# A separate issue order for the first pipeline steps of the GNN phase on the Scalar, Vector and Tensor engines, with step bodies factored into helpers

A Trainium2 kernel in raw Bass, reviewed for correctness before it was run.

## The reference

~~~python
import numpy as np
import jax
import jax.numpy as jnp
def _softmax(x, axis=-1):
    return jax.nn.softmax(x, axis=axis)
def _gelu(x):
    return jax.nn.gelu(x, approximate=True)
def _silu(x):
    return jax.nn.silu(x)
def _sigmoid(x):
    return jax.nn.sigmoid(x)
def _layernorm(x, axis=-1, eps=1e-05):
    m = jnp.mean(x, axis=axis, keepdims=True)
    v = jnp.var(x, axis=axis, keepdims=True)
    return (x - m) / jnp.sqrt(v + eps)
def _scatter_add(tgt, idx, src, axis=0):
    return tgt.at[idx].add(src)
def _segment_sum(src, seg, n):
    return jax.ops.segment_sum(src, seg, n)
kernel_name = 'mk_adj_ffn_d1_adj_r2_10da6a'
def setup_inputs(seed: int=0):
    np.random.seed(seed)
    _w = jnp.asarray
    def _rec_inputs():
        import jax
        import jax.numpy as jnp
        _gk = jax.random.key(seed)
        x = -0.0002928 + 1 * jax.random.normal(jax.random.fold_in(_gk, 1), (128, 64, 128), jnp.float32)
        _a = jax.random.bernoulli(jax.random.fold_in(_gk, 2), 0.125, (64, 64))
        _a = jnp.logical_or(_a, jnp.swapaxes(_a, -1, -2))
        _a = jnp.logical_or(_a, jnp.eye(64, dtype=bool))
        adj = _a.astype(jnp.int32)
        return (x, adj)
    x, adj = _rec_inputs()
    def _L0_gnn_setup():
        import jax, jax.numpy as jnp
        import numpy as np
        ALPHA = 0.2
        key = jax.random.key(seed)
        k1, k2, k3, k4 = jax.random.split(key, 4)
        B, N, Din, Dout = (8, 1024, 128, 128)
        h = jax.random.normal(k1, (B, N, Din), dtype=jnp.float32)
        adj = jax.random.randint(k2, (N, N), 0, 2, dtype=jnp.int32)
        w_bound = float(np.sqrt(6.0 / (Din + Dout)))
        a_bound = float(np.sqrt(6.0 / (2 * Dout + 1)))
        W = jax.random.uniform(k3, (Din, Dout), dtype=jnp.float32, minval=-w_bound, maxval=w_bound)
        a = jax.random.uniform(k4, (2 * Dout, 1), dtype=jnp.float32, minval=-a_bound, maxval=a_bound)
        return {'h': h, 'adj': adj, 'W': W, 'a': a}
    _L0_gnn_all = _L0_gnn_setup()
    _L0_gnn_in = {k: v for k, v in _L0_gnn_all.items() if k in ('W', 'a')}
    del _L0_gnn_all
    def _L0_ffn_setup():
        import jax, jax.numpy as jnp
        import numpy as np
        B, S, D, H, E, K = (8, 4096, 128, 512, 8, 2)
        key = jax.random.key(seed)
        ks = jax.random.split(key, 7)
        s_in = 1.0 / np.sqrt(D)
        s_hid = 1.0 / np.sqrt(H)
        return {'x': jax.random.normal(ks[0], (B, S, D), dtype=jnp.float32), 'Wg': jax.random.uniform(ks[1], (E, D), jnp.float32, -s_in, s_in), 'bg': jax.random.uniform(ks[2], (E,), jnp.float32, -s_in, s_in), 'W1': jax.random.uniform(ks[3], (E, H, D), jnp.float32, -s_in, s_in), 'b1': jax.random.uniform(ks[4], (E, H), jnp.float32, -s_in, s_in), 'W2': jax.random.uniform(ks[5], (E, D, H), jnp.float32, -s_hid, s_hid), 'b2': jax.random.uniform(ks[6], (E, D), jnp.float32, -s_hid, s_hid)}
    _L0_ffn_all = _L0_ffn_setup()
    _L0_ffn_in = {k: v for k, v in _L0_ffn_all.items() if k in ('Wg', 'bg', 'W1', 'b1', 'W2', 'b2')}
    del _L0_ffn_all
    return {'x': x, 'adj': adj, 'L0_gnn_W': _L0_gnn_in['W'], 'L0_gnn_a': _L0_gnn_in['a'], 'L0_ffn_Wg': _L0_ffn_in['Wg'], 'L0_ffn_bg': _L0_ffn_in['bg'], 'L0_ffn_W1': _L0_ffn_in['W1'], 'L0_ffn_b1': _L0_ffn_in['b1'], 'L0_ffn_W2': _L0_ffn_in['W2'], 'L0_ffn_b2': _L0_ffn_in['b2']}
def reference(x, adj, L0_gnn_W, L0_gnn_a, L0_ffn_Wg, L0_ffn_bg, L0_ffn_W1, L0_ffn_b1, L0_ffn_W2, L0_ffn_b2):
    import jax
    import jax.numpy as jnp
    def _L0_gnn_ref(h, adj, W, a):
        import jax, jax.numpy as jnp
        import numpy as np
        ALPHA = 0.2
        Wh = jnp.matmul(h, W)
        D = W.shape[1]
        e_src = jnp.matmul(Wh, a[:D])
        e_dst = jnp.matmul(Wh, a[D:])
        e = e_src + jnp.swapaxes(e_dst, 1, 2)
        e = jnp.where(e > 0, e, ALPHA * e)
        mask = (adj > 0)[None, :, :]
        e = jnp.where(mask, e, -jnp.inf)
        alpha_w = jax.nn.softmax(e, axis=-1)
        h_prime = jnp.matmul(alpha_w, Wh)
        return jax.nn.elu(h_prime)
    def _L0_ffn_ref(x, Wg, bg, W1, b1, W2, b2):
        import jax, jax.numpy as jnp
        import numpy as np
        B, S, D, H, E, K = (8, 4096, 128, 512, 8, 2)
        gate_scores = jnp.einsum('bsd,ed->bse', x, Wg) + bg
        topk_scores, topk_idx = jax.lax.top_k(gate_scores, K)
        topk_probs = jax.nn.softmax(topk_scores, axis=-1)
        combine = jnp.sum(topk_probs[..., None] * jax.nn.one_hot(topk_idx, E, dtype=x.dtype), axis=-2)
        out = jnp.zeros_like(x)
        for e in range(E):
            h = jax.nn.relu(jnp.einsum('bsd,hd->bsh', x, W1[e]) + b1[e])
            y = jnp.einsum('bsh,dh->bsd', h, W2[e]) + b2[e]
            out = out + combine[..., e:e + 1] * y
        return out
    x = x + _L0_gnn_ref(_layernorm(x, axis=-1), adj, L0_gnn_W, L0_gnn_a)
    x = x + _L0_ffn_ref(_layernorm(x, axis=-1), L0_ffn_Wg, L0_ffn_bg, L0_ffn_W1, L0_ffn_b1, L0_ffn_W2, L0_ffn_b2)
    return x
_drawn_inputs = setup_inputs
def setup_inputs(seed=0):
    import zlib
    import numpy as np
    out = dict(_drawn_inputs(seed))
    spreads = {}
    factors = {'L0_ffn_b1': 4.006, 'L0_ffn_b2': 3.186}
    for name, (base, spread) in spreads.items():
        noise = np.random.default_rng([zlib.crc32(name.encode()), seed]).standard_normal(out[name].shape)
        drawn = base * np.exp(spread * noise) if base else spread * noise
        out[name] = jnp.asarray(drawn.astype(out[name].dtype))
    for name, factor in factors.items():
        out[name] = (out[name] * factor).astype(out[name].dtype)
    return out
~~~

## The kernel before

This version passed the check below.

Parts that the change does not touch are left out, as marked.

~~~python
import concourse.bass as bass
from concourse import mybir
from contextlib import ExitStack
F32 = mybir.dt.float32
F32R = mybir.dt.float32r
BF16 = mybir.dt.bfloat16
I32 = mybir.dt.int32
U32 = mybir.dt.uint32
ALU = mybir.AluOpType
ACT = mybir.ActivationFunctionType
AX = mybir.AxisListType.X
P = 128
NODES = 64
TOKENS = 128 * NODES
D = 128
H = 512
E = 8
SUB = 4
GROUP = SUB * P
GROUPS = TOKENS // GROUP
HC = H // P
WEIGHT, ID = D, D + 1
ROW = D + 2
CAP = TOKENS + GROUP
EPS = 1e-5
SLOPE = 0.2
AHEAD = 4
BATCHES = [slice(0, 1), slice(1, AHEAD)]
BATCH = AHEAD - 1
FULL = TOKENS // GROUP
BUFS = 4
QUADS = 7
POOL_SUMS = 4
PE_SUMS = 7
PE_FIRST = 4
WARM_START, WARM_FIRST = 10, 8
FILL_STEP, FILL_NORM = 3, 8
SURE = 4
SURE_BLOCKS = 2 * SURE
SURE_GROUPS = 11
MOST_BLOCKS = TOKENS * 2 // GROUP + 2 * E
STAGES = 5
MASKED = -1e30
META = 4
LEAD = 2
FIRST = 1
HIGH, LOW = 14, 15
LOOP = 10
C_IDENT = 0
C_BEFORE = C_IDENT + P
C_EXPERT = C_BEFORE + P
C_BASE = C_EXPERT + 2 * SUB * E
C_TOKEN = C_BASE + SUB * E
C_PAD = C_TOKEN + 2 * SUB
C_FULL = C_PAD + SUB
C_END = C_FULL + FULL
def shape_constants(np):
    c = np.zeros((P, C_END), np.float32)
    c[:, C_IDENT:C_IDENT + P] = np.eye(P)
    c[:, C_BEFORE:C_BEFORE + P] = np.triu(np.ones((P, P)), 1)
    c[:, C_EXPERT:C_BASE] = np.tile(np.arange(E), 2 * SUB)
    c[:, C_BASE:C_TOKEN] = np.tile(np.arange(E) * CAP, SUB)
# ... lines 63 to 68 left out
def gnn_moe_kernel(nc, x, adj, w, wt, a, wg_t, bg, w1_t, b1_t, w2_t, b2_t, consts, out):
    ctx = ExitStack()
    with ctx:
        def sb(name, shape, dt=F32):
            return ctx.enter_context(nc.sbuf_tensor(name, shape, dt))
        def sem(name):
            return ctx.enter_context(nc.semaphore(name))
        slots = nc.dram_tensor("expert_slots", [E * CAP + LEAD * GROUP, ROW], F32, kind="Internal").ap()
        moe_rows = nc.dram_tensor("moe_rows", [2 * TOKENS + 2 * GROUP, D], F32, kind="Internal").ap()
# ... lines 78 to 184 left out
        bank = [ctx.enter_context(nc.psum_tensor(f"bank{n}", [P, 512], F32)) for n in range(8)]
# ... lines 186 to 346 left out
        def _(sp):
# ... lines 348 to 358 left out
            with sp.Fori(1, GROUPS // 2) as m:
                for q in range(2):
                    sp.wait_ge(x_in[q], 16 * m)
                    sp.dma_start(x_all[:, bass.ds(2 * m + q, 1), :, :],
                                 x_groups[bass.ds(2 * m + q, 1)].rearrange("g p s d -> p g s d")).then_inc(x_in[q], 16)
            sp.dma_start(w1_raw[:, :, :], w1_t).then_inc(c_w1, 16)
            sp.dma_start(w2_raw[:, :, :, :], w2_t).then_inc(c_w2, 16)
# ... lines 366 to 396 left out
            for e in range(E - 1):
                bounds.append(block_bound(sp, e))
                sp.wait_ge(pads_out, 16 * max(e + 1, 2))
                with sp.Fori(bounds[e], bounds[e + 1]) as i:
                    row = nc.s_assert_within((i - bounds[e]) * GROUP + rest_row(e), rest_row(e), (e + 1) * CAP - GROUP,
# ... lines 402 to 420 left out
        def _(pool):
# ... lines 422 to 428 left out
            for q in range(2):
                pool.wait_ge(x_in[q], 16 * (GROUPS // 2))
            for i in range(SURE_BLOCKS):
                nc.gpsimd.dma_start(slots[sure_row(i):sure_row(i) + GROUP, :].rearrange("(p s) r -> p s r", s=SUB),
                                    pad_rows[:, i // 2 % 2, :, :]).then_inc(sure_out, 16)
            pool.wait_ge(sure_out, 16 * SURE_BLOCKS)
            def step(t, groups, q, m):
                gr = groups[4]
                if gr is not None:
                    pool.wait_ge(slot_ok, gr + 1)
                    pool.wait_ge(rowx_ok, 32 * (gr + 1))
                    pool.sem_inc(stood, 1)
                    for k in range(2):
# ... lines 442 to 483 left out
        def _(act):
            nc.scalar.preload_act_table_set("natural_log_exp_and_others")
            act.wait_ge(c_cst, 16)
            nc.scalar.copy(act_scratch[:, :], cst[:, 0:1]).then_inc(yb_ok, FIRST)
            def high_halves(e):
                act.wait_ge(c_w1, 16)
# ... lines 490 to 492 left out
                nc.scalar.copy(w2_hi[:, bass.ds(e, 1), :, :].rearrange("p e c d -> p (e c d)"),
                               w2_raw[:, bass.ds(e, 1), :, :].rearrange("p e c d -> p (e c d)")).then_inc(hi_ok, 1)
            act.wait_ge(wa_ps, 1)
            nc.scalar.copy(w_a[:, :, :], ps_setup[:, 0:2 * P].rearrange("p (k j) -> p k j", k=2)).then_inc(wa_ok, 1)
            def first_root(b):
                n = BATCHES[b].stop - BATCHES[b].start
                act.wait_ge(var1_ok, b + 1)
                if b > 0:
                    act.wait_ge(rstd1_ok, b)
                nc.scalar.activation(log_v[:, 0:n, :], var1[:, BATCHES[b], :], ACT.Ln).then_inc(log1_ok, 1)
                act.wait_ge(log1_ok, b + 1)
                nc.scalar.activation(root[:, 0:n, :], log_v[:, 0:n, :], ACT.Exp, scale=-0.5).then_inc(root1_ok, 1)
            def gap_exp(gl):
                act.wait_ge(gap_ok, gl + 1)
                nc.scalar.activation(gap_e[:, :], gap[:, :], ACT.Exp).then_inc(gape_ok, 1)
            def softmax_exp(g1):
                act.wait_ge(neg_ok, g1 + 1)
                if later(g1):
                    act.wait_ge(prob_ps, g1)
                for j in range(SUB):
                    nc.scalar.activation(prob[:, j, :], score[:, j, :], ACT.Exp, bias=neg_max[:, j:j + 1],
                                         accum_out=psum_row[:, j:j + 1]).then_inc(exp_ok, 1)
            def turned_prob(g1):
                act.wait_ge(prob_ps, g1 + 1)
                if later(g1):
                    act.wait_ge(av_ps, g1)
                nc.scalar.copy(prob_t[:, :, :], tiles(ps_tp)).then_inc(prob_t_ok, 1)
            def second_root(gx):
                act.wait_ge(var2_ok, gx + 1)
                n = norms(gx)
                nc.scalar.activation(log2_v[:, 0:n, :], var2[:, 0:n, :], ACT.Ln).then_inc(log2_ok, 1)
                act.wait_ge(log2_ok, gx + 1)
                nc.scalar.activation(root2[:, 0:n, :], log2_v[:, 0:n, :], ACT.Exp, scale=-0.5).then_inc(root2_ok, 1)
            def elu_relu(g1):
                act.wait_ge(av_ps, g1 + 1)
                act.wait_ge(inv_ok, g1 + 1)
                if later(g1):
                    act.wait_ge(u_ok, g1)
                for j in range(SUB):
                    last = nc.scalar.activation(hrelu[:, j, :], tiles(ps_av)[:, j, :], ACT.Relu, scale=inv_sum[:, j:j + 1])
                last.then_inc(hrelu_ok, 1)
            def elu_exp(g1):
                for j in range(SUB):
                    last = nc.scalar.activation(hexp[:, j, :], tiles(ps_av)[:, j, :], ACT.Exp, scale=inv_sum[:, j:j + 1])
                last.then_inc(hexp_ok, 1)
            def second_norm(gx, q):
                act.wait_ge(shift_ok, gx + 1)
                if later(gx - 1):
                    act.wait_ge(rowx_ok, 32 * (gx - 1))
                for j in range(SUB):
                    nc.scalar.activation(xn2[q][:, j, :], x_all[:, bass.ds(gx, 1), j, :].rearrange("p g d -> p (g d)"), ACT.Identity, bias=shift[:, j:j + 1],
                                         scale=rstds[:, bass.ds(gx, 1), 0, j]).then_inc(xn2_ok, 1)
            def turned_norm(gx):
                act.wait_ge(xn2_ps, gx + 1)
                if later(gx):
                    act.wait_ge(gate_ps, gx)
                nc.scalar.copy(xn2_t[:, :], ps_t3[:, :]).then_inc(xn2_t_ok, 1)
            def step(t, groups, q, m):
                g0, g1, gx, gl, _ = groups
                if isinstance(t, int) and t == 0:
                    first_root(0)
                if g1 is not None:
                    softmax_exp(g1)
                if isinstance(t, int) and 0 <= t - HIGH < 2:
                    high_halves(t - HIGH)
                if g1 is not None:
                    turned_prob(g1)
                if gx is not None:
                    second_root(gx)
                if g0 is not None:
                    act.wait_ge(xn1_ps, g0 + 1)
                    if later(g0):
                        act.wait_ge(wh_ps, g0)
                    nc.scalar.copy(xn1_t[:, :], ps_t1[:, :]).then_inc(xn1_t_ok, 1)
                if gl is not None:
                    gap_exp(gl)
                if g1 is not None:
                    elu_relu(g1)
                    elu_exp(g1)
                if g0 is not None:
                    act.wait_ge(z_ps, g0 + 1)
                    if later(g0):
                        act.wait_ge(score_ok, g0)
                    nc.scalar.copy(z[:, :, :], tiles(ps_z)).then_inc(z_ok, 1)
                if gx is not None:
                    second_norm(gx, q)
                if g0 is not None:
                    act.wait_ge(wh_ps, g0 + 1)
                    nc.scalar.copy(wh[:, :, :], tiles(ps_wh)).then_inc(wh_ok, 1)
                if gx is not None:
                    turned_norm(gx)
                if isinstance(t, int) and t + 1 < len(BATCHES):
                    first_root(t + 1)
            def round_x(i):
                act.wait_ge(xs_ps, i + FIRST + 1)
                nc.scalar.copy(xh[:, :], ps_x[:, :]).then_inc(xh_ok, 1)
            def hidden(i, e, c):
                act.wait_ge(h_ps, HC * i + (c + 1))
                nc.scalar.activation(hr[c], ps_h[c][:, :], ACT.Relu, bias=b1_sb[:, e, c:c + 1]
                                     ).then_inc(r_ok, 1)
                if c % 2:
                    nc.scalar.activation(hh[:, c, :], ps_h[c][:, :], ACT.Relu, bias=b1_sb[:, e, c:c + 1]
                                         ).then_inc(hh_odd_ok, 1)
            def result(i, e):
                act.wait_ge(y_ps, i + 1)
                nc.scalar.activation(yb[:, :], ps_y[:, :], ACT.Identity, bias=b2_sb[:, e:e + 1]
                                     ).then_inc(yb_ok, 1)
            def drain():
                last = GROUPS - 1
                softmax_exp(last)
                turned_prob(last)
                second_root(last - 1)
                gap_exp(last - 2)
# ... lines 606 to 669 left out
            for g in range(GROUPS):
                act.wait_ge(final_ok, g + 1)
                act.dma_start(out_groups[g], x_all[:, g, :, :]).then_inc(out_ok, 16)
            act.wait_ge(out_ok, 16 * GROUPS)
        @block.vector
        def _(dve):
# ... lines 676 to 697 left out
            for t in range(SUB):
                last = nc.vector.tensor_scalar(mask_b[:, t, :], adj_i[:, :], 0, MASKED, ALU.is_le, ALU.mult)
            last.then_inc(mask_ok, 1)
            def first_stats(b):
                for g in range(BATCHES[b].start, BATCHES[b].stop):
                    dve.wait_ge(x_in[g % 2], 16 * (g // 2 + 1))
                    for j in range(SUB):
                        last = nc.vector.bn_stats(bn1[:, g - BATCHES[b].start, j, :], x_all[:, g, j, :])
# ... lines 706 to 711 left out
                dve.wait_ge(aggr1_ok, b + 1)
                nc.vector.tensor_scalar(var1[:, BATCHES[b], :], mv1[:, BATCHES[b], :, 1], EPS, None, ALU.add).then_inc(var1_ok, 1)
            def first_rstd(b):
                n = BATCHES[b].stop - BATCHES[b].start
                dve.wait_ge(root1_ok, b + 1)
                nc.vector.tensor_tensor(square[:, 0:n, :], root[:, 0:n, :], root[:, 0:n, :], ALU.mult).then_inc(square1_ok, 1)
                dve.wait_ge(square1_ok, 2 * b + 1)
                nc.vector.scalar_tensor_tensor(square[:, 0:n, :], square[:, 0:n, :], -0.5, var1[:, BATCHES[b], :], ALU.mult, ALU.mult
                                               ).then_inc(square1_ok, 1)
                dve.wait_ge(square1_ok, 2 * b + 2)
                nc.vector.scalar_tensor_tensor(rstd1[:, BATCHES[b], :], square[:, 0:n, :], 1.5, root[:, 0:n, :], ALU.add, ALU.mult
                                               ).then_inc(rstd1_ok, 1)
            def add_counts(gr):
                of_floor = isinstance(gr, int) and gr == SURE_GROUPS - 1
                dve.wait_ge(rank_ps, gr + 1)
                dve.wait_ge(base_ok, gr + 1)
                nc.vector.tensor_tensor(rank[:, :, :], ps_rank.rearrange("p (t e) -> p t e", t=SUB),
                                        base[:, :, :], ALU.add).then_inc(rank_ok, 1)
                nc.vector.tensor_tensor(count_f[:, bass.ds(gr + 1, 1), :].rearrange("p g e -> p (g e)"), ps_count,
                                        count_f[:, bass.ds(gr, 1), :].rearrange("p g e -> p (g e)"), ALU.add
                                        ).then_inc(floor_ok if of_floor else count_ok, 1)
                if of_floor:
                    dve.wait_ge(floor_ok, 1)
                    nc.vector.tensor_tensor(count_f[:, SURE_GROUPS, :], count_f[:, SURE_GROUPS, :], floor[:, :], ALU.max
                                            ).then_inc(count_ok, 1)
            def add_bases(gr):
                dve.wait_ge(rank_ok, gr + 1)
                nc.vector.tensor_tensor(slot_p[:, :, :, :], chosen[:, :, :, :],
                                        rank[:, None, :, :].to_broadcast([P, 2, SUB, E]), ALU.mult
                                        ).then_inc(slotp_ok, 1)
                dve.wait_ge(count_ok, gr + 1)
                nc.vector.tensor_tensor(base[:, :, :], count_f[:, bass.ds(gr + 1, 1), :].to_broadcast([P, SUB, E]),
                                        cst[:, C_BASE:C_TOKEN].rearrange("p (t e) -> p t e", t=SUB), ALU.add
                                        ).then_inc(base_ok, 1)
            def write_slots(gr, q, m):
                dve.wait_ge(slotp_ok, gr + 1)
                if later(m - 2):
                    dve.wait_ge(rows_out[q], 16 * 2 * SUB * (m - 2))
                with nc.allow_low_precision(reason="one term of a sum is a slot's number, the others are zero"):
                    nc.vector.tensor_reduce(slot_i[q][:, :], slot_p[:, :, :, :].rearrange("p k t e -> p (k t) e"),
                                            AX, ALU.add).then_inc(slot_ok, 1)
            def elu_sum(gx):
                dve.wait_ge(hrelu_ok, gx + 1)
                dve.wait_ge(hexp_ok, gx + 1)
                nc.vector.scalar_tensor_tensor(u[:, :, :], hrelu[:, :, :], 1.0, hexp[:, :, :], ALU.add, ALU.min
                                               ).then_inc(u_ok, 1)
            def residual(gx):
                dve.wait_ge(u_ok, gx + 1)
                nc.vector.scalar_tensor_tensor(x_all[:, bass.ds(gx, 1), :, :].rearrange("p g s d -> p (g s) d"),
                                               u[:, :, :], -1.0,
                                               x_all[:, bass.ds(gx, 1), :, :].rearrange("p g s d -> p (g s) d"),
                                               ALU.add, ALU.add).then_inc(x2_ok, 1)
            def second_stats(gx):
                dve.wait_ge(x2_ok, gx + 1)
                dve.sem_inc(met, 1)
                for j in range(SUB):
                    last = nc.vector.bn_stats(bn2[:, j, :], x_all[:, bass.ds(gx, 1), j, :].rearrange("p g d -> p (g d)"))
                last.then_inc(stats2_ok, 1)
            def next_tokens(gl):
                if later(gl):
                    dve.wait_ge(rowid_ok, gl)
                    dve.wait_ge(token_ok, gl)
                nc.vector.tensor_scalar(token_f[:, :, :], token_f[:, :, :], float(GROUP), None, ALU.add).then_inc(token_ok, 1)
            def second_var(gx):
                dve.wait_ge(stats2_ok, gx + 1)
                dve.sem_inc(met, 1)
# ... lines 778 to 788 left out
                if norms(gx) > 1:
                    nc.vector.tensor_copy(mean1[:, bass.ds(gx + AHEAD, 1), :].rearrange("p g s -> p (g s)"), mv3[:, :, 0]
                                          ).then_inc(mean1_ok, 1)
            def choose(gl):
                if not later(gl):
                    dve.wait_ge(c_bg, 16)
# ... lines 795 to 803 left out
                dve.wait_ge(top_ok, gl + 1)
                nc.vector.tensor_tensor(gap[:, :], top[:, :, 1], top[:, :, 0], ALU.subtract).then_inc(gap_ok, 1)
                for j in range(SUB):
                    last = nc.vector.max_index(top_i[:, j, :], top[:, j, :], logit[:, j, :])
# ... lines 808 to 816 left out
                nc.vector.tensor_tensor(above[:, :], top_f[:, 0, :], top_f[:, 1, :], ALU.is_gt).then_inc(above_ok, 1)
            def choose_both(gl):
                dve.wait_ge(chosen_ok, gl + 1)
                if later(gl):
                    dve.wait_ge(rank_ps, gl)
                nc.vector.tensor_tensor(chosen_b[:, :, :], chosen[:, 0, :, :], chosen[:, 1, :, :], ALU.add
                                        ).then_inc(chosenb_ok, 1)
            def newton_1(gx):
                dve.wait_ge(root2_ok, gx + 1)
                n = norms(gx)
                nc.vector.tensor_tensor(square2[:, 0:n, :], root2[:, 0:n, :], root2[:, 0:n, :], ALU.mult).then_inc(square2_ok, 1)
            def newton_2(gx):
                n = norms(gx)
                dve.wait_ge(square2_ok, 2 * gx + 1)
                nc.vector.scalar_tensor_tensor(square2[:, 0:n, :], square2[:, 0:n, :], -0.5, var2[:, 0:n, :], ALU.mult, ALU.mult
                                               ).then_inc(square2_ok, 1)
            def newton_3(gx):
                n = norms(gx)
                dve.wait_ge(square2_ok, 2 * gx + 2)
                if later(gx):
                    dve.wait_ge(xn2_ok, SUB * gx)
                nc.vector.scalar_tensor_tensor(rstds[:, bass.ds(gx, 1), 0:n, :].rearrange("p g k s -> p (g k) s"), square2[:, 0:n, :],
                                               1.5, root2[:, 0:n, :], ALU.add, ALU.mult).then_inc(rstd2_ok, 1)
            def second_shift(gx):
                dve.wait_ge(rstd2_ok, gx + 1)
                nc.vector.scalar_tensor_tensor(shift[:, :], mv2[:, :, 0], -1.0,
                                               rstds[:, bass.ds(gx, 1), 0, :].rearrange("p g s -> p (g s)"), ALU.mult, ALU.mult
                                               ).then_inc(shift_ok, 1)
            def gap_sum(gl):
                dve.wait_ge(gape_ok, gl + 1)
                nc.vector.tensor_scalar(gap_1[:, :], gap_e[:, :], 1.0, None, ALU.add).then_inc(gap1_ok, 1)
            def first_weight(gl, q, m):
                if later(m + (q - 2)):
                    dve.wait_ge(rows_out[1 - q], 16 * 2 * SUB * (m + (q - 2)))
                dve.wait_ge(gap1_ok, gl + 1)
                nc.vector.reciprocal(rows[1 - q][:, 0, :, WEIGHT], gap_1[:, :]).then_inc(p1_ok, 1)
            def second_weight(gl, q):
                dve.wait_ge(p1_ok, gl + 1)
                nc.vector.tensor_tensor(rows[1 - q][:, 1, :, WEIGHT], gap_e[:, :], rows[1 - q][:, 0, :, WEIGHT], ALU.mult
                                        ).then_inc(p2_ok, 1)
            def row_ids(gl, q):
                dve.wait_ge(token_ok, gl + 1)
                dve.wait_ge(above_ok, gl + 1)
                nc.vector.scalar_tensor_tensor(rows[1 - q][:, 0, :, ID].bitcast(I32), above[:, :], float(TOKENS), token_f[:, 0, :],
                                               ALU.mult, ALU.add)
                nc.vector.scalar_tensor_tensor(rows[1 - q][:, 1, :, ID].bitcast(I32), above[:, :], -float(TOKENS), token_f[:, 1, :],
                                               ALU.mult, ALU.add).then_inc(rowid_ok, 1)
            def step(t, groups, q, m):
                g0, g1, gx, gl, gr = groups
                if isinstance(t, int) and t == 0:
                    first_stats(0)
                if gr is not None:
                    add_counts(gr)
                    add_bases(gr)
                    write_slots(gr, q, m)
                if gx is not None and norms(gx) > 1:
                    dve.wait_ge(x_in[q], 16 * (m + 2))
                    for j in range(SUB):
                        nc.vector.bn_stats(bn3[:, j, :], x_all[:, bass.ds(gx + AHEAD, 1), j, :].rearrange("p g d -> p (g d)"))
                if gx is not None:
                    elu_sum(gx)
                if g1 is not None:
                    dve.wait_ge(z_ok, g1 + 1)
                    nc.vector.scalar_tensor_tensor(score[:, :, :], z[:, :, :], SLOPE, z[:, :, :], ALU.mult, ALU.max
                                                   ).then_inc(score_ok, 1)
                if g1 is not None:
                    dve.wait_ge(score_ok, g1 + 1)
                    nc.vector.tensor_reduce(neg_max[:, :], score[:, :, :], AX, ALU.max, negate=True).then_inc(neg_ok, 1)
                if gx is not None:
                    residual(gx)
                    second_stats(gx)
                if g0 is not None:
                    if isinstance(t, int) and t < len(BATCHES):
                        first_rstd(t)
                    if isinstance(g0, int) and g0 < AHEAD:
                        dve.wait_ge(rstd1_ok, 1 + (g0 >= BATCHES[1].start))
                        rstd_of, mean_of = rstd1[:, g0:g0 + 1, :], mv1[:, g0:g0 + 1, :, 0]
                    else:
                        dve.wait_ge(rstd2_ok, g0 - AHEAD + 1)
                        dve.wait_ge(mean1_ok, g0 - AHEAD + 1)
                        rstd_of, mean_of = rstds[:, bass.ds(g0 - AHEAD, 1), 1, :], mean1[:, bass.ds(g0, 1), :]
                    if later(g0):
                        dve.wait_ge(xn1_ps, g0)
                    for j in range(SUB):
                        nc.vector.tensor_scalar(xn1[:, j, :], x_all[:, bass.ds(g0, 1), j, :].rearrange("p g d -> p (g d)"),
                                                mean_of[:, :, j], rstd_of[:, :, j],
                                                ALU.subtract, ALU.mult
                                                ).then_inc(xn1_ok, 1)
                if gl is not None:
                    next_tokens(gl)
                if gx is not None:
                    second_var(gx)
                if gl is not None:
                    choose(gl)
                if g1 is not None:
                    dve.wait_ge(exp_ok, SUB * g1 + SUB)
                    if later(g1):
                        dve.wait_ge(hexp_ok, g1)
                    nc.vector.reciprocal(inv_sum[:, :], psum_row[:, :]).then_inc(inv_ok, 1)
                if gl is not None:
                    choose_both(gl)
                if gx is not None:
                    newton_1(gx)
                if gl is not None:
                    gap_sum(gl)
                if gx is not None:
                    newton_2(gx)
                if gl is not None:
                    first_weight(gl, q, m)
                if gx is not None:
                    newton_3(gx)
                if gl is not None:
                    second_weight(gl, q)
                if gx is not None:
                    second_shift(gx)
                if gl is not None:
                    row_ids(gl, q)
                if isinstance(t, int) and t + 1 < len(BATCHES):
                    first_stats(t + 1)
                if isinstance(t, int) and 0 <= t - LOW < 2:
                    low_halves(t - LOW)
            def low_halves(e):
                dve.wait_ge(hi_ok, e + 1)
# ... lines 940 to 946 left out
            def low_x(i):
                dve.wait_ge(xh_ok, i + 1)
                nc.vector.tensor_tensor(xl[:, :], ps_x[:, :], xh[:, :].bitcast(F32), ALU.subtract).then_inc(xl_ok, 1)
            def keep_meta(i):
                dve.wait_ge(xs_in, 16 * (i + 1))
# ... lines 952 to 981 left out
            def block_table():
# ... lines 983 to 986 left out
                dve.wait_ge(blocks_ok, 1)
                nc.vector.tensor_tensor(blocks_r[:, :], blocks_i[:, :], sure[:, :], ALU.subtract).then_inc(blocks_ok, 1)
                dve.wait_ge(blocks_ok, 2)
                nc.vector.tensor_scalar(blocks_m[:, :], blocks_r[:, :], 1.0, None, ALU.max).then_inc(blocks_ok, 1)
                dve.wait_ge(blocks_ok, 3)
                nc.vector.tensor_tensor_scan(until_f[:, :], ones8[:, :], blocks_m[:, :], float(SURE_BLOCKS), ALU.mult, ALU.add).then_inc(blocks_ok, 1)
                dve.wait_ge(blocks_ok, 4)
                nc.vector.tensor_copy(until_i[:, 0:E], until_f[:, :]).then_inc(table_ok, 1)
# ... lines 995 to 1061 left out
            dve.wait_ge(late_ok, 1)
            nc.vector.tensor_scalar(late_i[:, :, :], late_f[:, :, :], 0.5 - 0.5 / GROUP, None, ALU.subtract).then_inc(late_ok, 1)
            dve.wait_ge(late_ok, 2)
            nc.vector.tensor_copy(late_f[:, :, :], late_i[:, :, :]).then_inc(late_ok, 1)
# ... lines 1066 to 1103 left out
        def _(pe):
# ... lines 1105 to 1111 left out
            pe.wait_ge(a_rep_ok, 1)
            nc.tensor.matmul(ps_setup[:, 0:P], wt_sb[:, :], a_rep[:, 0, :], start=True, stop=True).then_inc(xs_ps, FIRST)
            nc.tensor.matmul(ps_setup[:, P:2 * P], wt_sb[:, :], a_rep[:, 1, :], start=True, stop=True).then_inc(wa_ps, 1)
            warm(WARM_FIRST)
            def fill(tile, n):
                for _ in range(n):
                    nc.tensor.matmul(tiles(tile), ident_b[:, :], mask_b[:, :, :], start=True, stop=True)
            def prob_turns(g1):
                if later(g1):
                    pe.wait_ge(prob_t_ok, g1)
                fill(ps_tp, FILL_STEP)
                for j in range(SUB):
                    pe.wait_ge(exp_ok, SUB * g1 + (j + 1))
                    last = nc.tensor.transpose(tiles(ps_tp)[:, j, :], prob[:, j, :], ident)
                last.then_inc(prob_ps, 1)
            def attend(g1):
                pe.wait_ge(prob_t_ok, g1 + 1)
                pe.wait_ge(wh_ok, g1 + 1)
                if later(g1):
                    pe.wait_ge(hexp_ok, g1)
                for j in range(SUB):
                    last = nc.tensor.matmul(tiles(ps_av)[:, j, :], prob_t[:, j, :], wh[:, j, :], start=True, stop=True)
                last.then_inc(av_ps, 1)
            def rank(gl):
                pe.wait_ge(chosenb_ok, gl + 1)
                if later(gl):
                    pe.wait_ge(count_ok, gl)
                nc.tensor.matmul(ps_rank, before_b[:, :], chosen_b[:, :, :], start=True, stop=False)
                for j in range(SUB - 1):
                    nc.tensor.matmul(ps_rank[:, (j + 1) * E:SUB * E].rearrange("p (t e) -> p t e", e=E), ones_b[:, :],
                                     chosen_b[:, j:j + 1, :].to_broadcast([P, SUB - 1 - j, E]), start=False, stop=False)
                for j in range(SUB):
                    last = nc.tensor.matmul(ps_count, ones_b[:, :], chosen_b[:, j, :], start=False, stop=j == SUB - 1)
                last.then_inc(rank_ps, 1)
            def norm_turns(gx, q):
                for j in range(SUB):
                    pe.wait_ge(xn2_ok, SUB * gx + (j + 1))
                    last = nc.tensor.transpose(tiles(ps_t3)[:, j, :], xn2[q][:, j, :], ident)
                last.then_inc(xn2_ps, 1)
            def gates(gx, tile):
                pe.wait_ge(xn2_t_ok, gx + 1)
                if later(gx):
                    pe.wait_ge(logit_ok, gx)
                else:
                    pe.wait_ge(c_wg, 16)
                for j in range(SUB):
                    last = nc.tensor.matmul(tile[:, j * E:(j + 1) * E], xn2_t[:, j * P:(j + 1) * P], wg_sb[:, :],
                                            start=True, stop=True)
                last.then_inc(gate_ps, 1)
            def step(t, groups, q, m):
                g0, g1, gx, gl, _ = groups
                if g1 is not None:
                    prob_turns(g1)
                if g0 is not None:
                    if later(g0):
                        pe.wait_ge(xn1_t_ok, g0)
                    for j in range(SUB):
                        pe.wait_ge(xn1_ok, SUB * g0 + (j + 1))
                        last = nc.tensor.transpose(tiles(ps_t1)[:, j, :], xn1[:, j, :], ident)
                    last.then_inc(xn1_ps, 1)
                if g1 is not None:
                    attend(g1)
                if gl is not None:
                    rank(gl)
                if g0 is not None:
                    pe.wait_ge(xn1_t_ok, g0 + 1)
                    if later(g0):
                        pe.wait_ge(z_ok, g0)
                    else:
                        pe.wait_ge(wa_ok, 1)
                        pe.wait_ge(mask_ok, 1)
                    nc.tensor.matmul(ps_z[:, :], ident_b[:, :], mask_b[:, :, :], start=True, stop=False)
                    nc.tensor.matmul(ps_z[:, :], w_a[:, 1, :], xn1_t[:, :], start=False, stop=False)
                    for j in range(SUB):
                        last = nc.tensor.matmul(tiles(ps_z)[:, j, :], xn1_t[:, j * P:(j + 1) * P], w_a[:, 0, :],
                                                start=False, stop=j == SUB - 1)
                    last.then_inc(z_ps, 1)
                if g0 is not None:
                    if later(g0):
                        pe.wait_ge(wh_ok, g0)
                    else:
                        pe.wait_ge(c_w, 16)
                    for j in range(SUB):
                        last = nc.tensor.matmul(tiles(ps_wh)[:, j, :], xn1_t[:, j * P:(j + 1) * P], w_sb[:, :],
                                                start=True, stop=True)
                    last.then_inc(wh_ps, 1)
                if gx is not None:
                    if later(gx):
                        pe.wait_ge(xn2_t_ok, gx)
                    fill(ps_t3, FILL_NORM)
                    norm_turns(gx, q)
                    gates(gx, ps_gate)
            def transpose_x(i):
                pe.wait_ge(xs_in, 16 * (i + 1))
                for t in range(SUB):
                    last = nc.tensor.transpose(ps_x[:, t * P:(t + 1) * P], xs[:, t, 0:D], ident)
                last.then_inc(xs_ps, 1)
            def transpose_y(i):
                pe.wait_ge(yb_ok, i + (FIRST + 1))
                pe.wait_ge(ys_ok, i + (1 + FIRST))
                for t in range(SUB):
                    last = nc.tensor.transpose(ps_yt[:, t * D:(t + 1) * D], yb[:, t * P:(t + 1) * P], ident)
                last.then_inc(yt_ps, 1)
            def hidden(i, e, c):
                chunk = slice(c * P, (c + 1) * P)
                if c == 0:
                    pe.wait_ge(xh_ok, i + 1)
                nc.tensor.matmul(ps_h[c][:, :], w1_hi[:, e, chunk], xh[:, :], start=True, stop=False)
                nc.tensor.matmul(ps_h[c][:, :], w1_lo[:, e, chunk], xh[:, :], start=False, stop=False)
                if c == 0:
# ... lines 1222 to 1242 left out
            def drain():
                last = GROUPS - 1
                prob_turns(last)
                attend(last)
                pe.wait_ge(xn1_t_ok, GROUPS)
                transpose_x(0)
                rank(last - 2)
                pe.wait_ge(lo_ok, 1)
                pe.wait_ge(z_ok, GROUPS)
                hidden(0, 0, 0)
                hidden(0, 0, 1)
                pe.wait_ge(xn2_t_ok, last - 1)
                norm_turns(last - 1, 0)
                hidden(0, 0, 2)
                pe.wait_ge(hexp_ok, GROUPS)
                hidden(0, 0, 3)
                pe.wait_ge(count_ok, last - 1)
# ... lines 1260 to 1293 left out
            for g in pe_groups:
                tile = sum_banks[g - PE_FIRST][:, :]
                pe.wait_ge(moe_got[g], 16)
                nc.tensor.matmul(tile, ident, x_all[:, g, :, :].rearrange("p s d -> p (s d)"), start=True, stop=False)
                nc.tensor.matmul(tile, ident, moe_in(0, g), start=False, stop=True).then_inc(pe_sum_ok, 1)
def kernel(x, adj, L0_gnn_W, L0_gnn_a, L0_ffn_Wg, L0_ffn_bg, L0_ffn_W1, L0_ffn_b1, L0_ffn_W2, L0_ffn_b2):
    import numpy as np
# ... lines 1301 to 1320 left out
    aps = {n: nc.dram_tensor(n, v.shape, mybir.dt.from_np(v.dtype), kind="ExternalInput").ap() for n, v in arrays.items()}
    out = nc.dram_tensor("out", (TOKENS, D), F32, kind="ExternalOutput").ap()
# ... lines 1323 to 1326 left out
~~~

## The change

While the five-stage software pipeline fills, steps 1 to 3 have fewer groups in flight than the steady state, so the steady issue order leaves engines waiting. The change adds `young_step` on the Scalar, Vector and Tensor engines. It issues the older groups' work first (ranking, gating, second norm) and then the newer groups' attention and first norm. The inline pieces of `step` become helpers such as `turned_first`, `leaky`, `first_norm`, `scores` and `project`, so that both orders share the same instructions and semaphore counts. All other steps keep their order.

~~~diff
--- before.py
+++ after.py
@@ -34,8 +34,9 @@
 PE_SUMS = 7
 PE_FIRST = 4
 WARM_START, WARM_FIRST = 10, 8
 FILL_STEP, FILL_NORM = 3, 8
+YOUNG = 5
 SURE = 4
 SURE_BLOCKS = 2 * SURE
 SURE_GROUPS = 11
 MOST_BLOCKS = TOKENS * 2 // GROUP + 2 * E
@@ -546,10 +547,43 @@
                 act.wait_ge(xn2_ps, gx + 1)
                 if later(gx):
                     act.wait_ge(gate_ps, gx)
                 nc.scalar.copy(xn2_t[:, :], ps_t3[:, :]).then_inc(xn2_t_ok, 1)
+            def turned_first(g0):
+                act.wait_ge(xn1_ps, g0 + 1)
+                if later(g0):
+                    act.wait_ge(wh_ps, g0)
+                nc.scalar.copy(xn1_t[:, :], ps_t1[:, :]).then_inc(xn1_t_ok, 1)
+            def raw_scores(g0):
+                act.wait_ge(z_ps, g0 + 1)
+                if later(g0):
+                    act.wait_ge(score_ok, g0)
+                nc.scalar.copy(z[:, :, :], tiles(ps_z)).then_inc(z_ok, 1)
+            def projected(g0):
+                act.wait_ge(wh_ps, g0 + 1)
+                nc.scalar.copy(wh[:, :, :], tiles(ps_wh)).then_inc(wh_ok, 1)
+            def young_step(t):
+                g0, g1, gx, gl = t, t - 1, t - 2, t - 3
+                if gl >= 0:
+                    gap_exp(gl)
+                if gx >= 0:
+                    second_root(gx)
+                softmax_exp(g1)
+                if gx >= 0:
+                    second_norm(gx, t % 2)
+                turned_prob(g1)
+                turned_first(g0)
+                if gx >= 0:
+                    turned_norm(gx)
+                elu_relu(g1)
+                elu_exp(g1)
+                raw_scores(g0)
+                projected(g0)
             def step(t, groups, q, m):
                 g0, g1, gx, gl, _ = groups
+                if isinstance(t, int) and 0 < t < YOUNG:
+                    young_step(t)
+                    return
                 if isinstance(t, int) and t == 0:
                     first_root(0)
                 if g1 is not None:
                     softmax_exp(g1)
@@ -559,27 +593,20 @@
                     turned_prob(g1)
                 if gx is not None:
                     second_root(gx)
                 if g0 is not None:
-                    act.wait_ge(xn1_ps, g0 + 1)
-                    if later(g0):
-                        act.wait_ge(wh_ps, g0)
-                    nc.scalar.copy(xn1_t[:, :], ps_t1[:, :]).then_inc(xn1_t_ok, 1)
+                    turned_first(g0)
                 if gl is not None:
                     gap_exp(gl)
                 if g1 is not None:
                     elu_relu(g1)
                     elu_exp(g1)
                 if g0 is not None:
-                    act.wait_ge(z_ps, g0 + 1)
-                    if later(g0):
-                        act.wait_ge(score_ok, g0)
-                    nc.scalar.copy(z[:, :, :], tiles(ps_z)).then_inc(z_ok, 1)
+                    raw_scores(g0)
                 if gx is not None:
                     second_norm(gx, q)
                 if g0 is not None:
-                    act.wait_ge(wh_ps, g0 + 1)
-                    nc.scalar.copy(wh[:, :, :], tiles(ps_wh)).then_inc(wh_ok, 1)
+                    projected(g0)
                 if gx is not None:
                     turned_norm(gx)
                 if isinstance(t, int) and t + 1 < len(BATCHES):
                     first_root(t + 1)
@@ -860,60 +887,103 @@
                 nc.vector.scalar_tensor_tensor(rows[1 - q][:, 0, :, ID].bitcast(I32), above[:, :], float(TOKENS), token_f[:, 0, :],
                                                ALU.mult, ALU.add)
                 nc.vector.scalar_tensor_tensor(rows[1 - q][:, 1, :, ID].bitcast(I32), above[:, :], -float(TOKENS), token_f[:, 1, :],
                                                ALU.mult, ALU.add).then_inc(rowid_ok, 1)
+            def ahead_stats(gx, q, m):
+                if norms(gx) > 1:
+                    dve.wait_ge(x_in[q], 16 * (m + 2))
+                    for j in range(SUB):
+                        nc.vector.bn_stats(bn3[:, j, :], x_all[:, bass.ds(gx + AHEAD, 1), j, :].rearrange("p g d -> p (g d)"))
+            def leaky(g1):
+                dve.wait_ge(z_ok, g1 + 1)
+                nc.vector.scalar_tensor_tensor(score[:, :, :], z[:, :, :], SLOPE, z[:, :, :], ALU.mult, ALU.max
+                                               ).then_inc(score_ok, 1)
+            def row_max(g1):
+                dve.wait_ge(score_ok, g1 + 1)
+                nc.vector.tensor_reduce(neg_max[:, :], score[:, :, :], AX, ALU.max, negate=True).then_inc(neg_ok, 1)
+            def first_norm(t, g0):
+                if isinstance(t, int) and t < len(BATCHES):
+                    first_rstd(t)
+                if isinstance(g0, int) and g0 < AHEAD:
+                    dve.wait_ge(rstd1_ok, 1 + (g0 >= BATCHES[1].start))
+                    rstd_of, mean_of = rstd1[:, g0:g0 + 1, :], mv1[:, g0:g0 + 1, :, 0]
+                else:
+                    dve.wait_ge(rstd2_ok, g0 - AHEAD + 1)
+                    dve.wait_ge(mean1_ok, g0 - AHEAD + 1)
+                    rstd_of, mean_of = rstds[:, bass.ds(g0 - AHEAD, 1), 1, :], mean1[:, bass.ds(g0, 1), :]
+                if later(g0):
+                    dve.wait_ge(xn1_ps, g0)
+                for j in range(SUB):
+                    nc.vector.tensor_scalar(xn1[:, j, :], x_all[:, bass.ds(g0, 1), j, :].rearrange("p g d -> p (g d)"),
+                                            mean_of[:, :, j], rstd_of[:, :, j],
+                                            ALU.subtract, ALU.mult
+                                            ).then_inc(xn1_ok, 1)
+            def inverse_sums(g1):
+                dve.wait_ge(exp_ok, SUB * g1 + SUB)
+                if later(g1):
+                    dve.wait_ge(hexp_ok, g1)
+                nc.vector.reciprocal(inv_sum[:, :], psum_row[:, :]).then_inc(inv_ok, 1)
+            def young_step(t):
+                q, m = t % 2, t // 2
+                g0, g1, gx, gl, gr = t, t - 1, t - 2, t - 3, t - 4
+                if gr >= 0:
+                    add_counts(gr)
+                    add_bases(gr)
+                    write_slots(gr, q, m)
+                if gl >= 0:
+                    next_tokens(gl)
+                    choose(gl)
+                    choose_both(gl)
+                if gx >= 0:
+                    elu_sum(gx)
+                    residual(gx)
+                    ahead_stats(gx, q, m)
+                    second_stats(gx)
+                    second_var(gx)
+                leaky(g1)
+                row_max(g1)
+                if gl >= 0:
+                    gap_sum(gl)
+                    first_weight(gl, q, m)
+                    second_weight(gl, q)
+                    row_ids(gl, q)
+                if gx >= 0:
+                    newton_1(gx)
+                    newton_2(gx)
+                    newton_3(gx)
+                    second_shift(gx)
+                first_norm(t, g0)
+                inverse_sums(g1)
             def step(t, groups, q, m):
                 g0, g1, gx, gl, gr = groups
+                if isinstance(t, int) and 0 < t < YOUNG:
+                    young_step(t)
+                    return
                 if isinstance(t, int) and t == 0:
                     first_stats(0)
                 if gr is not None:
                     add_counts(gr)
                     add_bases(gr)
                     write_slots(gr, q, m)
-                if gx is not None and norms(gx) > 1:
-                    dve.wait_ge(x_in[q], 16 * (m + 2))
-                    for j in range(SUB):
-                        nc.vector.bn_stats(bn3[:, j, :], x_all[:, bass.ds(gx + AHEAD, 1), j, :].rearrange("p g d -> p (g d)"))
                 if gx is not None:
+                    ahead_stats(gx, q, m)
                     elu_sum(gx)
                 if g1 is not None:
-                    dve.wait_ge(z_ok, g1 + 1)
-                    nc.vector.scalar_tensor_tensor(score[:, :, :], z[:, :, :], SLOPE, z[:, :, :], ALU.mult, ALU.max
-                                                   ).then_inc(score_ok, 1)
-                if g1 is not None:
-                    dve.wait_ge(score_ok, g1 + 1)
-                    nc.vector.tensor_reduce(neg_max[:, :], score[:, :, :], AX, ALU.max, negate=True).then_inc(neg_ok, 1)
+                    leaky(g1)
+                    row_max(g1)
                 if gx is not None:
                     residual(gx)
                     second_stats(gx)
                 if g0 is not None:
-                    if isinstance(t, int) and t < len(BATCHES):
-                        first_rstd(t)
-                    if isinstance(g0, int) and g0 < AHEAD:
-                        dve.wait_ge(rstd1_ok, 1 + (g0 >= BATCHES[1].start))
-                        rstd_of, mean_of = rstd1[:, g0:g0 + 1, :], mv1[:, g0:g0 + 1, :, 0]
-                    else:
-                        dve.wait_ge(rstd2_ok, g0 - AHEAD + 1)
-                        dve.wait_ge(mean1_ok, g0 - AHEAD + 1)
-                        rstd_of, mean_of = rstds[:, bass.ds(g0 - AHEAD, 1), 1, :], mean1[:, bass.ds(g0, 1), :]
-                    if later(g0):
-                        dve.wait_ge(xn1_ps, g0)
-                    for j in range(SUB):
-                        nc.vector.tensor_scalar(xn1[:, j, :], x_all[:, bass.ds(g0, 1), j, :].rearrange("p g d -> p (g d)"),
-                                                mean_of[:, :, j], rstd_of[:, :, j],
-                                                ALU.subtract, ALU.mult
-                                                ).then_inc(xn1_ok, 1)
+                    first_norm(t, g0)
                 if gl is not None:
                     next_tokens(gl)
                 if gx is not None:
                     second_var(gx)
                 if gl is not None:
                     choose(gl)
                 if g1 is not None:
-                    dve.wait_ge(exp_ok, SUB * g1 + SUB)
-                    if later(g1):
-                        dve.wait_ge(hexp_ok, g1)
-                    nc.vector.reciprocal(inv_sum[:, :], psum_row[:, :]).then_inc(inv_ok, 1)
+                    inverse_sums(g1)
                 if gl is not None:
                     choose_both(gl)
                 if gx is not None:
                     newton_1(gx)
@@ -1157,45 +1227,69 @@
                 for j in range(SUB):
                     last = nc.tensor.matmul(tile[:, j * E:(j + 1) * E], xn2_t[:, j * P:(j + 1) * P], wg_sb[:, :],
                                             start=True, stop=True)
                 last.then_inc(gate_ps, 1)
+            def first_turns(g0):
+                if later(g0):
+                    pe.wait_ge(xn1_t_ok, g0)
+                for j in range(SUB):
+                    pe.wait_ge(xn1_ok, SUB * g0 + (j + 1))
+                    last = nc.tensor.transpose(tiles(ps_t1)[:, j, :], xn1[:, j, :], ident)
+                last.then_inc(xn1_ps, 1)
+            def scores(g0):
+                pe.wait_ge(xn1_t_ok, g0 + 1)
+                if later(g0):
+                    pe.wait_ge(z_ok, g0)
+                else:
+                    pe.wait_ge(wa_ok, 1)
+                    pe.wait_ge(mask_ok, 1)
+                nc.tensor.matmul(ps_z[:, :], ident_b[:, :], mask_b[:, :, :], start=True, stop=False)
+                nc.tensor.matmul(ps_z[:, :], w_a[:, 1, :], xn1_t[:, :], start=False, stop=False)
+                for j in range(SUB):
+                    last = nc.tensor.matmul(tiles(ps_z)[:, j, :], xn1_t[:, j * P:(j + 1) * P], w_a[:, 0, :],
+                                            start=False, stop=j == SUB - 1)
+                last.then_inc(z_ps, 1)
+            def project(g0):
+                if later(g0):
+                    pe.wait_ge(wh_ok, g0)
+                else:
+                    pe.wait_ge(c_w, 16)
+                for j in range(SUB):
+                    last = nc.tensor.matmul(tiles(ps_wh)[:, j, :], xn1_t[:, j * P:(j + 1) * P], w_sb[:, :],
+                                            start=True, stop=True)
+                last.then_inc(wh_ps, 1)
+            def young_step(t):
+                g0, g1, gx, gl = t, t - 1, t - 2, t - 3
+                if gl >= 0:
+                    rank(gl)
+                fill(ps_t3, FILL_NORM)
+                if gx >= 0:
+                    if later(gx):
+                        pe.wait_ge(xn2_t_ok, gx)
+                    norm_turns(gx, t % 2)
+                prob_turns(g1)
+                first_turns(g0)
+                attend(g1)
+                if gx >= 0:
+                    gates(gx, ps_gate)
+                scores(g0)
+                project(g0)
             def step(t, groups, q, m):
                 g0, g1, gx, gl, _ = groups
+                if isinstance(t, int) and 0 < t < YOUNG:
+                    young_step(t)
+                    return
                 if g1 is not None:
                     prob_turns(g1)
                 if g0 is not None:
-                    if later(g0):
-                        pe.wait_ge(xn1_t_ok, g0)
-                    for j in range(SUB):
-                        pe.wait_ge(xn1_ok, SUB * g0 + (j + 1))
-                        last = nc.tensor.transpose(tiles(ps_t1)[:, j, :], xn1[:, j, :], ident)
-                    last.then_inc(xn1_ps, 1)
+                    first_turns(g0)
                 if g1 is not None:
                     attend(g1)
                 if gl is not None:
                     rank(gl)
                 if g0 is not None:
-                    pe.wait_ge(xn1_t_ok, g0 + 1)
-                    if later(g0):
-                        pe.wait_ge(z_ok, g0)
-                    else:
-                        pe.wait_ge(wa_ok, 1)
-                        pe.wait_ge(mask_ok, 1)
-                    nc.tensor.matmul(ps_z[:, :], ident_b[:, :], mask_b[:, :, :], start=True, stop=False)
-                    nc.tensor.matmul(ps_z[:, :], w_a[:, 1, :], xn1_t[:, :], start=False, stop=False)
-                    for j in range(SUB):
-                        last = nc.tensor.matmul(tiles(ps_z)[:, j, :], xn1_t[:, j * P:(j + 1) * P], w_a[:, 0, :],
-                                                start=False, stop=j == SUB - 1)
-                    last.then_inc(z_ps, 1)
-                if g0 is not None:
-                    if later(g0):
-                        pe.wait_ge(wh_ok, g0)
-                    else:
-                        pe.wait_ge(c_w, 16)
-                    for j in range(SUB):
-                        last = nc.tensor.matmul(tiles(ps_wh)[:, j, :], xn1_t[:, j * P:(j + 1) * P], w_sb[:, :],
-                                                start=True, stop=True)
-                    last.then_inc(wh_ps, 1)
+                    scores(g0)
+                    project(g0)
                 if gx is not None:
                     if later(gx):
                         pe.wait_ge(xn2_t_ok, gx)
                     fill(ps_t3, FILL_NORM)
~~~

## The check

The check is the build for the chip, then a run in the instruction-level simulator with its race detector on. The run must end, and the outputs must be finite and agree with the reference within bounds. The ways it can end:

A. it passes
B. a data race: two accesses to the same memory (SBUF, PSUM or DRAM) that nothing orders, a PSUM bank conflict among them
C. a semaphore race: a wait that different increments can meet, or an increment or clear that is not ordered with a wait and can change what the wait sees
D. deadlock or hang: instructions wait on each other for ever, whether the build finds the cycle, the simulator stops, or the run times out
E. NaN or inf turns up in an output or on the way
F. wrong values: finite, but they differ from the reference by more than the check allows
G. a read of memory that was never written or still holds another tile's data, or an access out of bounds
H. the build refuses the kernel: no space, an operand or instruction that the hardware rules do not allow, or a check of the builder such as low-precision accumulation
I. the chip stops the program with an error

## The review, before the run

The arithmetic is untouched. What can break is a cyclic wait, or a hazard that the old order covered without an explicit wait. In step t the groups are g0=t, g1=t-1, gx=t-2, gl=t-3, gr=t-4, and `young_step` runs for t=1..4.

**Same work per step.** The special cases left out of `young_step` never fall in 1..4. `first_root(t + 1)` and `first_stats(t + 1)` fire only at t=0, since `len(BATCHES)` is 2. `high_halves` and `low_halves` need t≥14. `first_rstd(1)` still runs at t=1 through `first_norm`. Each step does the same set of increments as before, so counts at the boundaries 0→1 and 4→5 match.

**Indices.** `q, m = t % 2, t // 2` gives group t+2 the wait `x_in[q]` ≥ 16*(m+2), which is right. Buffer `xn2[t % 2]` matches `norm_turns(last - 1, 0)` in the drain. At t=4, `first_norm` takes the `rstds`/`mean1` path with waits of 1, both met by step 2.

**Deadlock, one full step.**
- Vector runs the `gr` work, `choose`, `choose_both`, `elu_sum` through `second_var`, `leaky` and `row_max`. These need only step t-1 results from Scalar and Tensor.
- Scalar `gap_exp`, `second_root` and `softmax_exp` need exactly those. They release `gap_sum` and `newton_1`, and the Vector chain then reaches `second_shift`.
- `second_norm` follows, then PE `norm_turns`, `prob_turns` and `first_turns`. `first_turns` needs `first_norm`, which does not wait on this step's PE work.
- `turned_prob` releases `attend`; `turned_norm` releases `gates`; `turned_first` releases `scores` and `project`. `elu_relu` needs `av_ps` and `inv_ok`, and both lie upstream.
- `gates` needs `logit_ok` ≥ gx, which `choose(gx-1)` gives early in the same step. `rank(gl)` at the head of PE needs `chosenb_ok` from `choose_both`, which waits only for `gates` of step t-1 and the previous `rank`.
- `second_norm(2)` at t=4 waits for `rowx_ok` ≥ 32, the copy of group 0 whose data was ready at t=2.

No cycle appears.

**Least trusted place: `fill(ps_t3, FILL_NORM)`.** It now precedes `pe.wait_ge(xn2_t_ok, gx)`, so PE could overwrite a bank that Scalar is still copying. However, `gates(gx-1)` in the previous step already waited for `xn2_t_ok` ≥ gx. At t=3 that is ≥1 from `gates(0)`; at t=4 it is ≥2 from `gates(1)`. At t=1 and t=2 no norm has been copied from this bank yet. If the bank is shared with `ps_setup`, `scores(0)` already waited for `wa_ok`. It also waited for `mask_ok`, so the fill's `mask_b` operand is ready.

**Hazards without a direct wait.**
- `wh` rewritten by `projected(g0)` while `attend(g1)` reads it: `elu_relu(g1)` waits for `av_ps` first. Held.
- `score` and `neg_max`: the previous `inverse_sums` waited for all four `exp_ok`. Held.
- `psum_row`: the previous reciprocal precedes `row_max`, whose `neg_ok` gates the exp. Held.
- `gap`, `gap_e`, `var2`, `root2`: the previous step's `gap_sum` and Newton operations still precede this step's writers and increments. Held.
- `shift`: `newton_3` waits for `xn2_ok` ≥ 4*gx. Held.
- `chosen`: `add_bases(gr)` precedes `choose(gl)` on Vector, and `write_slots(gr)` between them waits for `slotp_ok`. Held.
- `bn3`: `ahead_stats` still precedes the `second_stats` increment that `second_var` waits for. Held.
- `rows` weights and ids: `row_ids(g)` at step g+3 precedes `write_slots(g)` at g+4, whose `slot_ok` releases the scatter. Held.

**PSUM.** The other banks keep their explicit waits: `prob_t_ok`, `xn1_t_ok`, `hexp_ok`, `z_ok`, `wh_ok`, `logit_ok`, `count_ok`. The Trainium skill's PSUM page says a first matmul clears the accumulate bits of its whole bank. The `ps_z` group and the rank/count group are still issued without interruption, so no partial sum is lost.

**Same-engine read after write.** The Vector engine page of the Trainium skill requires a semaphore there. `u_ok`, `x2_ok`, `stats2_ok`, `score_ok`, `gap1_ok` and `p1_ok` all remain inside the moved helpers, including where the operations are now adjacent.

The residual risk lies in parts not shown: bank aliases, and the bodies of `choose` and `second_var`.

A 0.89, B 0.04, C 0.01, D 0.03, E 0.005, F 0.01, G 0.005, H 0.005, I 0.005

Forecast: A

## The result

The version passed the check. It also gave the right result on a Trainium2 chip.

## Which parts matter

Each of these was run through the same check:

- the change without its part at lines 1166 to 1197 (from `if later(g0):`) of the kernel before: passed the check

## Why

The change keeps every instruction, semaphore and wait value, and reorders steps 1 to 4 on three engines. It adds one thing: `fill(ps_t3, FILL_NORM)` now also runs at t=1, where the old step skipped it for want of a `gx` group; its matmuls raise no semaphore. Two things could break: a cycle between the new queue orders, or a hazard that only the old order covered.

**The orders agree.** Take a step t from 2 to 4, with `gx = t - 2`.
- Scalar issues `second_norm`, `turned_prob`, `turned_first`, `turned_norm`, `elu_relu`, `elu_exp`, `raw_scores`, `projected`.
- Tensor issues `norm_turns`, `prob_turns`, `first_turns`, `attend`, `gates`, `scores`, `project`.
- Each Scalar copy follows the Tensor work that feeds it. `gates` waits on `pe.wait_ge(xn2_t_ok, gx + 1)`, which `turned_norm` raises before Scalar reaches `raw_scores`.
- Vector reaches `row_max`, then the Newton chain, `first_norm` and `inverse_sums` without needing this step's Tensor work.
- `rank(gl)` at the head of the Tensor queue needs `choose_both(gl)`. Of Tensor's work, that in turn needs `gates` and `rank` of earlier steps; the wait on `gates` lies in the part of `choose` that is not shown. The `count_ok` wait in `rank`, where it applies, is raised by `add_counts(gr)` at the head of the Vector queue.

**The slip that would have hung it.** Suppose the Tensor order had moved while Scalar kept the steady order.
- In Scalar's steady code, `turned_prob` comes before `second_norm`. In Tensor's young code, `norm_turns` comes before `prob_turns`.
- At step 2 Scalar would wait in `turned_prob` for `prob_ps`, which is raised behind `norm_turns`. Tensor would wait in `norm_turns` for `xn2_ok`, which is raised behind `turned_prob`. Neither could move.
- That variant was not run; the conclusion comes from the queue order.

**The early fill.** `fill(ps_t3, FILL_NORM)` now precedes `pe.wait_ge(xn2_t_ok, gx)`, so it could have overwritten a bank Scalar was still copying.
- At t=3 (`gx` = 1), `gates(0)` in step 2 has already waited for `xn2_t_ok` ≥ 1. At t=4, `gates(1)` has waited for ≥ 2. The later wait is therefore already met.
- At t=1 and t=2 no norm has been turned in that bank. The operand `mask_b` is covered by `pe.wait_ge(mask_ok, 1)` in `scores(0)`.
- Without the wait inside `gates`, nothing in the listing would order the early fill after the Scalar copy.

**Counts and omitted branches.** `0 < t < YOUNG` means t = 1 to 4.
- `first_root(t + 1)` and `first_stats(t + 1)` fire only at t=0, since `BATCHES` has two entries. `high_halves` starts at 14 and `low_halves` at 15.
- Admitting t=0 would have dropped `first_stats` and `first_root`, and `rstd1_ok` would never rise.
- `first_rstd(1)` survives inside `first_norm` at t=1. At t=4 the `rstds` path needs `rstd2_ok` ≥ 1, which step 2 gives.

**Reused buffers.** `wh` is rewritten by `projected(g0)` only after `elu_relu(g1)` has waited `act.wait_ge(av_ps, g1 + 1)`, so `attend(g1)` has read it. `chosen` is rewritten by `choose(gl)` only after `write_slots` has waited `dve.wait_ge(slotp_ok, gr + 1)`. The waits between Vector operations that became neighbours, such as `u_ok` in `residual` after `elu_sum`, stay inside the helpers.

**What the evidence does not settle.** The one partial run left out the swap of inline code for helpers in Tensor's steady `step`. The two forms hold the same lines, and that run still had the young order on all three engines, so its pass shows that the swap is neutral and isolates no part of the young order. The passes with the race detector on are the evidence for that order. No run shows which single wait is essential. Bank aliases and the bodies of `choose` and `second_var` are left out of the listing, so the argument there rests on the pass alone.

## On a chip

This version also gave the right result on a Trainium2 chip, so here the simulator's pass was borne out. In general a pass does not fix the chip's timing, and the Trainium skill's PSUM page says that two engines meeting in one bank and quadrant are not arbitrated but raise an error and can corrupt data. How often the chip run was repeated is not shown.

## The review in hindsight

The forecast was right. The deciding step was the walk through one full step across the three queues, ending in "No cycle appears." It matched the main waits between engines to their raisers and to the raisers' places in their own queues: `turned_prob` releases `attend`, `turned_norm` releases `gates`, `turned_first` releases `scores` and `project`.

The second useful step was naming `fill(ps_t3, FILL_NORM)` as least trusted and closing it with numbers. The wait in `gates(gx-1)` already gives `xn2_t_ok` ≥ 1 at t=3 and ≥ 2 at t=4, so moving the fill ahead of its wait costs no safety against the Scalar copy of that bank. Checking that the omitted special cases fall outside steps 1 to 4 was equally needed.

The review left its residual doubt on the bank aliases and on the bodies of `choose` and `second_var`, which the listing does not show. Its heading "Same work per step" passes over one addition, the fill at t=1, which raises no semaphore and so leaves the counts as they were. No other flaw was found in its argument.

## What to carry to other kernels

When a change reorders work on several in-order engines, write the new queues side by side for one step. Check that every wait is raised by something ahead of the matching point in the other queue; reordering one engine alone can close a cycle. When an instruction moves ahead of its wait, look for an earlier wait on the same engine that already guarantees the same count, and check it with numbers for each trip. A run that leaves out only a like-for-like refactoring still contains the reordering, so it does not show which part of the reordering matters.
